# Causal attention layer followed by a RoPE attention and mixture-of-experts block

A Trainium2 kernel in raw Bass, and a series of changes to it. Each change is traced through the code, then its result is given.

For each of two batches the kernel runs a first attention layer (`S1`), then a 16-head rotary attention taken in pairs of heads (`PRO`, a seven-turn `BODY` loop, `LAST`), then a gated expert layer (`POST`). The sync engine loads weights and rows and stores `rows` to `out`; Pool splits attention weights and values into high and low parts; the scalar and vector engines evacuate PSUM and do norms, exponentials and splits; the tensor engine transposes and multiplies into the `ps_s`, `ps_t` and `ps_m` banks, each `product` being three matmuls summed in PSUM. Every engine runs its own batch loop. Apart from the setup semaphores `const_ld` and `const_done`, order between engines comes from semaphores wrapped in `Count`, which never fall: `Where.wait` computes the value to wait for from the batch, the section, the turn of the loop and an event index `n`, where `n = -1` means everything before the section (in `BODY`, before that turn). A `lead` of one step, declared for some counts and added once before the loops, keeps their `n = -1` targets in the first batch's `S1` at one step instead of zero.

## The inputs

The reference program's inputs, by name, type and shape:

~~~text
L0_attn_x: float32 [2, 1024, 256]
L0_attn_qkv: float32 [256, 768]
L0_attn_o_proj: float32 [256, 256]
L0_attn_gamma: float32 [256]
L0_attn_beta: float32 [256]
L0_ffn_wq: float32 [256, 2048]
L0_ffn_bq: float32 [2048]
L0_ffn_wk: float32 [256, 2048]
L0_ffn_bk: float32 [2048]
L0_ffn_wv: float32 [256, 2048]
L0_ffn_bv: float32 [2048]
L0_ffn_wo: float32 [2048, 256]
L0_ffn_bo: float32 [256]
L0_ffn_ln1_w: float32 [256]
L0_ffn_ln1_b: float32 [256]
L0_ffn_ln2_w: float32 [256]
L0_ffn_ln2_b: float32 [256]
L0_ffn_w_gate: float32 [256, 4]
L0_ffn_we1: float32 [4, 256, 256]
L0_ffn_be1: float32 [4, 256]
L0_ffn_we2: float32 [4, 256, 256]
L0_ffn_be2: float32 [4, 256]
~~~

## The kernel

This version passes the check below. Parts that the changes do not touch are left out, as marked.

~~~python
from contextlib import ExitStack
import numpy as np
import concourse.bass as bass
from concourse import mybir
F32 = mybir.dt.float32
F32R = mybir.dt.float32r
BF16 = mybir.dt.bfloat16
ALU = mybir.AluOpType
ACT = mybir.ActivationFunctionType
AX = mybir.AxisListType
P = 128
BATCH, T, D = 2, 1024, 256
NT = T // P
KD = D // P
HEADS, HD = 16, 128
PAIRS = HEADS // 2
EXPERTS, INNER = 4, 256
EPS = 1e-5
CH = 512
NC = T // CH
TC = CH // P
MASKED = -1e30
S1_SCALE = 1.0 / 16.0
HEAD_SCALE = float(1.0 / np.sqrt(HD))
THETA = 10000.0
SECTIONS = ("S1", "PRO", "BODY", "LAST", "POST")
TG0 = [0, 1, 2, 3, 4, 6, 8, 10]
TG = [[i + 1] if i < 4 else [4, i - 3] for i in range(NT)]
NTG = 12
KEYS = [[(0, 256)], [(0, 256)], [(0, 384)], [(0, 512)],
        [(0, 512), (512, 256)], [(0, 512), (512, 256)], [(0, 512), (512, 384)], [(0, 512), (512, 512)]]
QK = [("qk", h, n) for h in range(2) for n in range(4)]
def _att(h, v):
    pv = lambda c: [("pv", x, c) for x in ((0, 1) if h is None else (h,))]
    wo = lambda c: [("wo", h, c, g) for g in range(2)]
    return pv(0) + wo(0) + [("v", x) for x in v[:1]] + pv(1) + [("v", x) for x in v[1:]] + wo(1)
SHARED = {
    "S1": QK + [("v", g) for g in range(4)] + _att(None, []),
    "PRO": QK[:4] + [("v", g) for g in range(4)],
    "BODY": QK[4:] + _att(0, [0, 1]) + QK[:4] + _att(1, [2, 3]),
    "LAST": QK[4:] + _att(0, []) + _att(1, []),
    "POST": [("mid", n) for n in range(2 * 2 * EXPERTS)],
}
class Count:
    def __init__(self, sem, s1=0, pro=0, body=0, last=0, post=0, step=1, lead=0):
        self.sem, self.body, self.step, self.lead = sem, body, step, lead
        n = dict(zip(SECTIONS, (s1, pro, body * (PAIRS - 1), last, post)))
        self.first = {s: sum(n[x] for x in SECTIONS[:k]) for k, s in enumerate(SECTIONS)}
        self.batch = sum(n.values())
class Where:
    def __init__(self, eng, b, section, it=0):
        self.eng, self.b, self.section, self.it, self.known = eng, b, section, it, {}
    def wait(self, count, n):
        key = (count.batch * count.step, count.body * count.step)
        if key not in self.known:
            turns = self.it * key[1] if self.section == "BODY" else 0
            self.known[key] = self.eng.snap(self.b * key[0] + turns)
        self.eng.wait_ge(count.sem, self.known[key] + (count.lead + count.first[self.section] + n + 1) * count.step)
    def lead(self, *counts):
        for count in counts:
            self.eng.sem_inc(count.sem, count.lead * count.step)
    def place(self, use):
        return SHARED[self.section].index(use)
def build(nc, A):
    with ExitStack() as ctx:
        def sb(name, shape, dt=F32):
            return ctx.enter_context(nc.sbuf_tensor(name, shape, dt))
        def counted(name, **n):
            return Count(ctx.enter_context(nc.semaphore(name)), **n)
        def sem(name):
            return ctx.enter_context(nc.semaphore(name))
        ps_s = ctx.enter_context(nc.psum_tensor("ps_s", [P, 4, 512], F32))
        ps_t = ctx.enter_context(nc.psum_tensor("ps_t", [P, 2, 512], F32))
        ps_m = ctx.enter_context(nc.psum_tensor("ps_m", [P, 2, 512], F32))
        ident = sb("ident", [P, P])
        ident_bf = sb("ident_bf", [P, P], BF16)
        mask = sb("mask", [P, P])
        mask_bf = sb("mask_bf", [P, P], BF16)
        minus_half = sb("minus_half", [P, NT])
# ... lines 80 to 140 left out
        e21 = sb("e21", [P, NT, 1])
        comb = sb("comb", [P, NT, EXPERTS])
        const_ld = sem("const_ld")
        const_done = sem("const_done")
        x_ld = counted("x_ld", s1=2, step=16)
        norm_step = counted("norm_step", s1=3, pro=6, post=6)
        norm_rstd = counted("norm_rstd", s1=1, pro=2, post=2)
        norm_rows = counted("norm_rows", s1=8, pro=16, post=16)
        norm_T = counted("norm_T", s1=4, pro=4, post=4)
        norm_f = counted("norm_f", s1=4, pro=4, post=4)
        norm_hi = counted("norm_hi", s1=4, pro=4, post=4)
        norm_lo = counted("norm_lo", s1=4, pro=4, post=4)
        added = counted("added", pro=2, post=1)
        qk_ld = [counted("qkA_ld", s1=2, pro=4, body=4, step=16),
                 counted("qkB_ld", s1=2, pro=4, body=4, step=16)]
        v_ld = counted("v_ld", s1=1, pro=2, body=2, step=16)
        wo_ld = [counted("woA_ld", s1=1, pro=1, body=1, step=16),
                 counted("woB_ld", s1=1, body=1, last=1, step=16)]
        qk_w = [counted("qkA_w", lead=1, s1=2, pro=2, body=2), counted("qkB_w", lead=1, s1=2, pro=2, body=2)]
        v_w = counted("v_w", lead=1, s1=2, pro=2, body=2)
        wo_w = [counted("woA_w", lead=1, s1=2, pro=2, body=2), counted("woB_w", lead=1, s1=2, body=2, last=2)]
        qk_mm = counted("qk_mm", lead=1, s1=8, pro=4, body=8, last=4)
        s1_hi = counted("s1_hi", s1=8)
        s1_lo = counted("s1_lo", s1=8)
        qb_done = counted("qb_done", pro=4, body=8, last=4)
        swapped = [counted("swap_even", pro=4, body=8, last=4, step=16),
                   counted("swap_odd", pro=4, body=8, last=4, step=16)]
        rot_done = counted("rot_done", pro=4, body=8, last=4)
        cos_done = counted("cos_done", pro=4, body=8, last=4)
        rope_done = counted("rope_done", pro=4, body=8, last=4)
        qk_hi_done = counted("qk_hi_done", pro=4, body=8, last=4)
        qk_lo_done = counted("qk_lo_done", pro=4, body=8, last=4)
        v_mm = counted("v_mm", lead=1, s1=4, pro=4, body=4)
        v_staged = counted("v_staged", s1=4, pro=4, body=4)
        v_split = [counted("vA_split", s1=8, pro=8, body=8), counted("vB_split", s1=8, body=8, last=8)]
        s_mm = counted("s_mm", s1=8, body=16, last=16)
        max_done = counted("max_done", s1=8, body=16, last=16)
        exp_done = counted("exp_done", s1=8, body=16, last=16)
        t_mm = counted("t_mm", s1=12, body=24, last=24)
        t_hi = counted("t_hi", s1=12, body=24, last=24)
        t_lo = counted("t_lo", s1=12, body=24, last=24)
        pv_mm = counted("pv_mm", s1=4, body=4, last=4)
        o_hi = counted("o_hi", s1=4, body=4, last=4)
        o_lo = counted("o_lo", s1=4, body=4, last=4)
        rinv_done = counted("rinv_done", s1=2, body=4, last=4)
        wo_mm = counted("wo_mm", lead=1, s1=4, body=8, last=8)
        acc_done = counted("acc_done", s1=4, body=8, last=8)
        we_ld = counted("we_ld", last=1, post=1, step=16)
        we_hi = counted("we_hi", last=1, post=1)
        we_lo = counted("we_lo", lead=1, last=1, post=1)
        be2_ld = counted("be2_ld", post=1, step=16)
        gate_mm = counted("gate_mm", post=1)
        gate_in = counted("gate_in", post=2)
        gate_exp = counted("gate_exp", post=2)
        GATE_LINKS = 23
        gate_link = counted("gate_link", post=GATE_LINKS)
        mid_mm = counted("mid_mm", post=16)
        gelu_done = counted("gelu_done", post=16)
        mid_hi = counted("mid_hi", post=16)
        mid_lo = counted("mid_lo", post=16)
        out_mm = counted("out_mm", post=16)
        mixed = counted("mixed", post=16)
        bias2 = counted("bias2", post=8)
        stored = counted("stored", lead=1, post=1, step=16)
        block = ctx.enter_context(nc.Block())
        SETUP_DMAS = 11
        @block.sync
        def _(sp):
            w_attn = A["L0_attn_qkv"]
            def first_loads():
                for dst, src in ((cos_t[:, :], A["rope_cos"]), (sin_t[:, :], A["rope_sin"])):
                    sp.dma_start(dst, src).then_inc(const_ld, 16)
                with nc.allow_non_contiguous_dma(reason="a few short vectors, once"):
                    for m, name in enumerate(("attn_gamma", "ffn_ln1_w", "ffn_ln2_w")):
                        sp.dma_start(ln_w[:, m, :], A["L0_" + name].rearrange("(k p) -> p k", p=P)).then_inc(const_ld, 16)
                    for m, name in enumerate(("attn_beta", "ffn_ln1_b", "ffn_ln2_b")):
                        sp.dma_start(ln_b[:, m, :], A["L0_" + name].rearrange("(k p) -> p k", p=P)).then_inc(const_ld, 16)
                    sp.dma_start(be1[:, :, :].rearrange("p e i -> p (e i)"),
                                 A["L0_ffn_be1"].rearrange("e (i p) -> p (e i)", p=P)).then_inc(const_ld, 16)
                    sp.dma_start(w_gate[:, :, :], A["L0_ffn_w_gate"].rearrange("(k p) e -> p k e", p=P)).then_inc(const_ld, 16)
                    sp.dma_start(bo[:, 0, :], A["L0_ffn_bo"].partition_broadcast(P)).then_inc(const_ld, 16)
            def at(offset):
                return offset if isinstance(offset, int) else sp.snap(offset)
            def load_qk(w, h, head):
                cols = bass.ds(at(head * HD), HD)
                w.wait(qk_w[h], -1)
                sp.dma_start(wqk_st[:, h, 0], A["L0_ffn_wq"][:, cols].rearrange("(k p) n -> p k n", p=P)).then_inc(qk_ld[h].sem, 16)
                sp.dma_start(wqk_st[:, h, 1], A["L0_ffn_wk"][:, cols].rearrange("(k p) n -> p k n", p=P)).then_inc(qk_ld[h].sem, 16)
                sp.dma_start(bqk_st[:, h, 0:1], A["L0_ffn_bq"][cols].unsqueeze(1)).then_inc(qk_ld[h].sem, 16)
                sp.dma_start(bqk_st[:, h, 1:2], A["L0_ffn_bk"][cols].unsqueeze(1)).then_inc(qk_ld[h].sem, 16)
            def load_v(w, pair):
                cols = bass.ds(at(pair * 2 * HD), 2 * HD)
                w.wait(v_staged, -1)
                sp.dma_start(wv_st[:, :, :], A["L0_ffn_wv"][:, cols].rearrange("(k p) n -> p k n", p=P)).then_inc(v_ld.sem, 16)
                sp.dma_start(bv[:, 0, :], A["L0_ffn_bv"][cols].partition_broadcast(P)).then_inc(v_ld.sem, 16)
            def load_wo(w, h, head):
                rows_ = bass.ds(at(head * HD), HD)
                w.wait(wo_w[h], -1)
                sp.dma_start(wo_st[:, h, :], A["L0_ffn_wo"][rows_, :]).then_inc(wo_ld[h].sem, 16)
            def swap(w, g):
                w.wait(qb_done, g)
                r = g % 2
                half = HD // 2
                sp.dma_start(qs[0:half, r, :], qb[half:HD, r, :]).then_inc(swapped[r].sem, 16)
                sp.dma_start(qs[half:HD, r, :], qb[0:half, r, :]).then_inc(swapped[r].sem, 16)
            first_loads()
            Where(sp, 0, "S1").lead(stored)
            with sp.Fori(0, BATCH) as b:
                w = Where(sp, b, "S1")
                b = sp.snap(b)
                x_rows = A["L0_attn_x"][bass.ds(b, 1)].rearrange("o (t p) d -> p (o t) d", p=P)
                w.wait(we_lo, -1)
                sp.dma_start(stage[:, :, :], x_rows).then_inc(x_ld.sem, 16)
                for h in range(2):
                    w.wait(qk_w[h], -1)
                    for j in range(2):
                        cols = slice(j * D + h * HD, j * D + (h + 1) * HD)
                        sp.dma_start(wqk_st[:, h, j], w_attn[:, cols].rearrange("(k p) n -> p k n", p=P)).then_inc(qk_ld[h].sem, 16)
                w.wait(v_w, -1)
                sp.dma_start(wv_st[:, :, :], w_attn[:, 2 * D:3 * D].rearrange("(k p) n -> p k n", p=P)).then_inc(v_ld.sem, 16)
                for h in range(2):
                    w.wait(wo_w[h], -1)
                    sp.dma_start(wo_st[:, h, :], A["L0_attn_o_proj"][h * P:(h + 1) * P, :]).then_inc(wo_ld[h].sem, 16)
                w.wait(v_split[1], 7)
                sp.dma_start(stage[:, :, :], x_rows).then_inc(x_ld.sem, 16)
                w = Where(sp, b, "PRO")
                load_qk(w, 0, 0)
                load_v(w, 0)
                load_wo(w, 0, 0)
                load_qk(w, 1, 1)
                for g in range(4):
                    swap(w, g)
                with sp.Fori(0, PAIRS - 1) as it:
                    w = Where(sp, b, "BODY", it)
                    swap(w, 0)
                    swap(w, 1)
                    load_v(w, it + 1)
                    load_wo(w, 1, it * 2 + 1)
                    load_qk(w, 0, it * 2 + 2)
                    swap(w, 2)
                    swap(w, 3)
                    swap(w, 4)
                    swap(w, 5)
                    load_wo(w, 0, it * 2 + 2)
                    load_qk(w, 1, it * 2 + 3)
                    swap(w, 6)
                    swap(w, 7)
                w = Where(sp, b, "LAST")
                swap(w, 0)
                swap(w, 1)
                load_wo(w, 1, HEADS - 1)
                swap(w, 2)
                swap(w, 3)
                w.wait(v_split[1], 7)
                sp.dma_start(stage[:, :, :].rearrange("p (e k) n -> p e k n", k=KD),
                             A["L0_ffn_we1"].rearrange("e (k p) n -> p e k n", p=P)).then_inc(we_ld.sem, 16)
                w = Where(sp, b, "POST")
                w.wait(we_lo, -1)
                sp.dma_start(stage[:, :, :].rearrange("p (e k) n -> p e k n", k=KD),
                             A["L0_ffn_we2"].rearrange("e (k p) n -> p e k n", p=P)).then_inc(we_ld.sem, 16)
                w.wait(rope_done, -1)
                sp.dma_start(be2[:, :, :], A["L0_ffn_be2"].partition_broadcast(P)).then_inc(be2_ld.sem, 16)
                out_rows = A["out"][bass.ds(b, 1)].rearrange("o (t p) d -> p (o t) d", p=P)
                w.wait(norm_rows, 15)
                sp.dma_start(out_rows, rows[:, :, :]).then_inc(stored.sem, 16)
            sp.wait_ge(stored.sem, 16 * (stored.lead + BATCH))
        @block.gpsimd
        def _(pool):
            pool.memset(ident[:, :], 0.0)
            pool.memset(mask[:, :], 0.0)
            pool.memset(minus_half[:, :], -0.5)
            pool.memset(ones[:, :, :], 1.0)
            pool.memset(bias_scale[:, 0:1], HEAD_SCALE)
            pool.memset(bias_scale[:, 1:2], 1.0)
            pool.memset(beats[:, :, :, :], 0.0)
            pool.memset(pT_hi[:, NT - 1, 2 * P:3 * P].bitcast(F32), 0.0)
            pool.memset(pT_lo[:, NT - 1, 2 * P:3 * P].bitcast(F32), 0.0).then_inc(const_done, 1)
            pool.wait_ge(const_done, 1)
            pool.affine_select(out=ident[:, :], in_=ident[:, :], compare_op=ALU.not_equal, fill=1.0,
                               base=0, pattern=[[-1, P]], channel_multiplier=1)
            pool.affine_select(out=mask[:, :], in_=mask[:, :], compare_op=ALU.is_ge, fill=MASKED,
                               base=0, pattern=[[-1, P]], channel_multiplier=1).then_inc(const_done, 1)
            pool.wait_ge(const_done, 2)
            pool.tensor_copy(ident_bf[:, :], ident[:, :])
            pool.tensor_copy(mask_bf[:, :], mask[:, :]).then_inc(const_done, 1)
            def norm_power(w, n):
                w.wait(norm_step, 3 * n + 2)
                pool.tensor_tensor(rstd[:, :], var[:, :], minus_half[:, :], ALU.pow).then_inc(norm_rstd.sem, 1)
            def split(w, hi, lo, src, count, n):
                one = ones[:, :, :] if len(src.shape) == 3 else ones[:, :, 0]
                pool.tensor_tensor(hi, src, one.to_broadcast(src.shape), ALU.mult).then_inc(count.sem, 1)
                w.wait(count, n)
                pool.tensor_tensor(lo, src, hi.bitcast(F32), ALU.subtract).then_inc(count.sem, 1)
            def split_qk(w, h, k, last_dma, use):
                w.wait(qk_ld[h], last_dma)
                w.wait(qk_mm, use)
                if w.section != "S1":
                    pool.tensor_tensor(bqk[:, h, :], bqk_st[:, h, :], bias_scale[:, :], ALU.mult)
                flat = "p j k n -> p (j k n)"
                split(w, wqk_hi[:, h].rearrange(flat), wqk_lo[:, h].rearrange(flat),
                      wqk_st[:, h].rearrange(flat), qk_w[h], 2 * k)
            def split_v_weights(w, last_dma, use):
                w.wait(v_ld, last_dma)
                w.wait(v_mm, use)
                flat = "p k n -> p (k n)"
                split(w, wv_hi[:, :, :].rearrange(flat), wv_lo[:, :, :].rearrange(flat),
                      wv_st[:, :, :].rearrange(flat), v_w, 0)
            def split_wo(w, h, use):
                w.wait(wo_ld[h], 0)
                w.wait(wo_mm, use)
                split(w, wo_hi[:, h], wo_lo[:, h], wo_st[:, h], wo_w[h], 0)
            def split_values(w, h, g, k):
                w.wait(v_staged, g)
                tiles, cols = slice(2 * k, 2 * k + 2), slice(h * HD, (h + 1) * HD)
                split(w, v_hi[:, tiles, cols], v_lo[:, tiles, cols], stage[:, tiles, cols], v_split[h], 2 * k)
            def rotate(w, g, c):
                w.wait(swapped[g % 2], g // 2 * 2 + 1)
                if w.section != "PRO" or g >= 2:
                    w.wait(rope_done, g - 2)
                pool.tensor_tensor(rot[:, g % 2, :], qs[:, g % 2, :], sin_t[:, c * CH:(c + 1) * CH],
                                   ALU.mult).then_inc(rot_done.sem, 1)
            def low_qk(w, g, h):
                w.wait(qk_hi_done, g)
                hi, lo = ((q_hi, q_lo), (k_hi, k_lo))[g % 4 // 2]
                cols = slice(g % 2 * CH, (g % 2 + 1) * CH)
                pool.tensor_tensor(lo[:, h, cols], roped[:, g % 2, :], hi[:, h, cols].bitcast(F32),
                                   ALU.subtract).then_inc(qk_lo_done.sem, 1)
            def rope(w, g, h):
                for k in range(5):
                    if k < 4:
                        rotate(w, g + k, k % 2)
                    if k:
                        low_qk(w, g + k - 1, h)
            def low_expert(w, n):
                w.wait(we_hi, 0)
                lo = (q_lo, k_lo)[n]
                hi = (q_hi, k_hi)[n]
                pool.tensor_tensor(lo[:, :, :].rearrange("p h n -> p (h n)"), stage[:, :, :].rearrange("p t n -> p (t n)"),
                                   hi[:, :, :].rearrange("p h n -> p (h n)").bitcast(F32),
                                   ALU.subtract).then_inc(we_lo.sem, 1)
            Where(pool, 0, "S1").lead(*qk_w, v_w, *wo_w, we_lo)
            with pool.Fori(0, BATCH) as b:
                w = Where(pool, b, "S1")
                norm_power(w, 0)
                split_qk(w, 0, 0, 1, -1)
                split_qk(w, 1, 0, 1, -1)
                split_v_weights(w, 0, -1)
                split_wo(w, 0, -1)
                split_wo(w, 1, -1)
                for k in range(4):
                    for h in range(2):
                        split_values(w, h, k, k)
                w = Where(pool, b, "PRO")
                split_qk(w, 0, 0, 3, -1)
                split_v_weights(w, 1, -1)
                norm_power(w, 0)
                norm_power(w, 1)
                split_wo(w, 0, -1)
                rope(w, 0, 0)
# ... lines 400 to 403 left out
                split_qk(w, 1, 0, 3, -1)
                with pool.Fori(0, PAIRS - 1) as it:
                    w = Where(pool, b, "BODY", it)
                    rope(w, 0, 1)
                    w.wait(pv_mm, -1)
# ... lines 409 to 420 left out
                    split_values(w, 0, 3, 3)
                w = Where(pool, b, "LAST")
                rope(w, 0, 1)
                w.wait(pv_mm, -1)
# ... lines 425 to 427 left out
                low_expert(w, 0)
                w = Where(pool, b, "POST")
                norm_power(w, 0)
                low_expert(w, 1)
# ... lines 432 to 437 left out
        def _(act):
            act.wait_ge(const_ld, 16 * SETUP_DMAS)
            def norm_affine(w, m):
                for u in range(4):
                    w.wait(norm_T, u)
                    c, k = u // 2, u % 2
                    act.activation(hf[:, k, c, :], ps_s[:, u, :], ACT.Identity, bias=ln_b[:, m, k:k + 1],
                                   scale=ln_w[:, m, k:k + 1]).then_inc(norm_f.sem, 1)
            def high_qk_s1(w, n):
                w.wait(qk_mm, n)
                hi = (q_hi, k_hi)[n % 4 // 2]
                act.activation(hi[:, n // 4, n % 2 * CH:(n % 2 + 1) * CH], ps_m[:, n % 2, :], ACT.Identity,
                               scale=S1_SCALE if n % 4 < 2 else 1.0).then_inc(s1_hi.sem, 1)
            def add_bias(w, g, h):
                w.wait(qk_mm, g)
                if w.section != "PRO" or g >= 2:
                    w.wait(rope_done, g - 2)
                j = g % 4 // 2
                act.activation(qb[:, g % 2, :], ps_m[:, w.place(("qk", h, g % 4)) % 2, :], ACT.Identity,
                               bias=bqk[:, h, j:j + 1], scale=(HEAD_SCALE, 1.0)[j]).then_inc(qb_done.sem, 1)
            def high_qk(w, g, h):
                w.wait(rope_done, g)
                hi = (q_hi, k_hi)[g % 4 // 2]
                act.activation(hi[:, h, g % 2 * CH:(g % 2 + 1) * CH], roped[:, g % 2, :],
                               ACT.Copy).then_inc(qk_hi_done.sem, 1)
            def exponent(w, n, i, a):
                w.wait(max_done, n)
                if i >= 2:
                    w.wait(t_mm, (n - i) // 8 * NTG + TG0[i - 1] - 1)
                elif w.section != "S1":
                    w.wait(t_mm, (n - i) // 8 * NTG - (1 if i else 3))
                k = (i + 1) * P
                act.activation(prob[:, i % 2, 0:k], ps_s[:, :, :].rearrange("p a n -> p (a n)")[:, i % 2 * T:i % 2 * T + k],
                               ACT.Exp, bias=nmax[:, a, i:i + 1], accum_out=rsum[:, a, i:i + 1]).then_inc(exp_done.sem, 1)
            def high_p(w, t0, i):
                for j, size in enumerate(TG[i]):
                    n = t0 + TG0[i] + j
                    w.wait(t_mm, n)
                    first = 4 * j + (4 if i < 4 else 0)
                    act.activation(pT_hi[:, first:first + size, i % 4 * P:(i % 4 + 1) * P],
                                   ps_t[:, n % 2, 0:size * P].rearrange("p (j q) -> p j q", q=P),
                                   ACT.Copy).then_inc(t_hi.sem, 1)
            def high_o(w, n, h, use):
                w.wait(pv_mm, n)
                act.activation(oT_hi[:, h, :], ps_m[:, w.place(use) % 2, :], ACT.Copy).then_inc(o_hi.sem, 1)
# ... lines 483 to 498 left out
            def high_expert(w, n):
                w.wait(we_ld, 0)
                if n == 0:
                    w.wait(s_mm, 15)
                hi = (q_hi, k_hi)[n]
                act.activation(hi[:, :, :].rearrange("p h n -> p (h n)"), stage[:, :, :].rearrange("p t n -> p (t n)"),
                               ACT.Copy).then_inc(we_hi.sem, 1)
# ... lines 506 to 542 left out
        def _(dve):
# ... lines 544 to 560 left out
            def split_norm(w):
                for u in range(4):
                    c, k = u // 2, u % 2
                    w.wait(norm_f, u)
                    dve.tensor_copy(hT_hi[:, k, c * CH:(c + 1) * CH], hf[:, k, c, :]).then_inc(norm_hi.sem, 1)
                for u in range(4):
                    c, k = u // 2, u % 2
                    w.wait(norm_hi, u)
                    dve.tensor_tensor(hT_lo[:, k, c * CH:(c + 1) * CH], hf[:, k, c, :],
                                      hT_hi[:, k, c * CH:(c + 1) * CH].bitcast(F32), ALU.subtract).then_inc(norm_lo.sem, 1)
            def low_qk_s1(w, n):
                w.wait(s1_hi, n)
                hi, lo = ((q_hi, q_lo), (k_hi, k_lo))[n % 4 // 2]
                cols = slice(n % 2 * CH, (n % 2 + 1) * CH)
                dve.scalar_tensor_tensor(lo[:, n // 4, cols], ps_m[:, n % 2, :], S1_SCALE if n % 4 < 2 else 1.0,
                                         hi[:, n // 4, cols].bitcast(F32), ALU.mult,
                                         ALU.subtract).then_inc(s1_lo.sem, 1)
            def stage_values(w, g):
                w.wait(v_mm, g)
                src = ps_m[:, w.place(("v", g)) % 2, :].rearrange("p (t n) -> p t n", n=D)
                dst = stage[:, 2 * g:2 * g + 2, :]
                if w.section == "S1":
                    dve.tensor_copy(dst, src).then_inc(v_staged.sem, 1)
                else:
                    dve.tensor_tensor(dst, src, bv[:, :, :].to_broadcast([P, 2, D]), ALU.add).then_inc(v_staged.sem, 1)
            def rotate(w, g, c):
                w.wait(qb_done, g)
                if w.section != "PRO" or g >= 2:
                    w.wait(qk_lo_done, g - 2)
                dve.tensor_tensor(roped[:, g % 2, :], qb[:, g % 2, :], cos_t[:, c * CH:(c + 1) * CH],
                                  ALU.mult).then_inc(cos_done.sem, 1)
                w.wait(rot_done, g)
                w.wait(cos_done, g)
                dve.tensor_tensor(roped[:, g % 2, :], roped[:, g % 2, :], rot[:, g % 2, :],
                                  ALU.add).then_inc(rope_done.sem, 1)
            def row_max(w, n, i, a):
                w.wait(s_mm, n)
                k = (i + 1) * P
                dve.tensor_reduce(nmax[:, a, i:i + 1], ps_s[:, :, :].rearrange("p a n -> p (a n)")[:, i % 2 * T:i % 2 * T + k],
                                  AX.X, ALU.max, negate=True).then_inc(max_done.sem, 1)
            def low_p(w, t0, i):
                for j, size in enumerate(TG[i]):
                    n = t0 + TG0[i] + j
                    w.wait(t_hi, n)
                    first = 4 * j + (4 if i < 4 else 0)
                    part = (slice(None), slice(first, first + size), slice(i % 4 * P, (i % 4 + 1) * P))
                    dve.tensor_tensor(pT_lo[part], ps_t[:, n % 2, 0:size * P].rearrange("p (j q) -> p j q", q=P),
                                      pT_hi[part].bitcast(F32), ALU.subtract).then_inc(t_lo.sem, 1)
            def low_o(w, n, h, use):
                w.wait(o_hi, n)
                dve.tensor_tensor(oT_lo[:, h, :], ps_m[:, w.place(use) % 2, :], oT_hi[:, h, :].bitcast(F32),
                                  ALU.subtract).then_inc(o_lo.sem, 1)
            def accumulate(w, a, c, wo0, r0, use, base):
# ... lines 614 to 616 left out
                for g in range(2):
                    n = wo0 + 2 * c + g
                    w.wait(wo_mm, n)
                    if w.section != "S1":
                        w.wait(acc_done, n - 4)
# ... lines 622 to 626 left out
                    last.then_inc(acc_done.sem, 1)
            def attention(w, a, n0, t0, pv0, wo0, r0, outs, use, rope_of, values, base, ahead):
                for i in range(NT):
                    if i + 1 < NT:
# ... lines 631 to 652 left out
                def link(ins):
                    ins.then_inc(gate_link.sem, 1)
                    w.wait(gate_link, links[0])
                    links[0] += 1
# ... lines 657 to 687 left out
            def high_mid(w, n):
                w.wait(gelu_done, n)
                if n >= 4:
                    w.wait(out_mm, 2 * (n // 2 - 2) + 1)
                dve.tensor_copy(pT_hi[:, n % 4, :], gelu[:, n % 2, :]).then_inc(mid_hi.sem, 1)
# ... lines 693 to 710 left out
            with dve.Fori(0, BATCH) as b:
                w = Where(dve, b, "S1")
                w.wait(x_ld, 0)
                w.wait(stored, -1)
                norm(w, 0, stage, rows)
                split_norm(w)
# ... lines 717 to 764 left out
        def _(pe):
            pe.wait_ge(const_done, 3)
            pe.wait_ge(const_ld, 16 * SETUP_DMAS)
            def product(out, lhs, rhs, first, last):
                for k, (x, y) in enumerate(((0, 0), (0, 1), (1, 0))):
                    ins = pe.matmul(out, lhs[x], rhs[y], start=first and k == 0, stop=last and k == 2)
                return ins
            def norm_transpose(w, first_row):
                for u in range(4):
                    c, k = u // 2, u % 2
                    w.wait(norm_rows, first_row + TC * (c + 1) - 1)
                    for t in range(TC):
                        last = pe.transpose(ps_s[:, u, t * P:(t + 1) * P], rows[:, TC * c + t, k * P:(k + 1) * P], ident[:, :])
                    last.then_inc(norm_T.sem, 1)
            def shared_bank(w, use):
                n = w.place(use)
                if n >= 2:
                    w.wait(*free_of(w, n - 2))
                elif w.section in ("BODY", "LAST"):
                    w.wait(acc_done, n - 2)
                return ps_m[:, n % 2, :]
            def free_of(w, n):
                use = SHARED[w.section][n]
                kind = use[0]
                before = sum(u[0] == kind for u in SHARED[w.section][:n])
                if kind == "qk":
                    return (s1_lo if w.section == "S1" else qb_done), before
                return {"v": v_staged, "pv": o_lo, "wo": acc_done, "mid": gelu_done}[kind], before
            def project_qk(w, n, h, g):
                out = shared_bank(w, ("qk", h, g))
                j, c = g // 2, g % 2
                for k in range(KD):
                    last = product(out, (wqk_hi[:, h, j, k, :], wqk_lo[:, h, j, k, :]),
                                   (hT_hi[:, k, c * CH:(c + 1) * CH], hT_lo[:, k, c * CH:(c + 1) * CH]),
                                   k == 0, k == KD - 1)
                last.then_inc(qk_mm.sem, 1)
            def project_v(w, g):
                out = shared_bank(w, ("v", g))
                for t in range(2):
                    rows_ = slice((2 * g + t) * P, (2 * g + t + 1) * P)
                    for k in range(KD):
                        last = product(out[:, t * D:(t + 1) * D], (hT_hi[:, k, rows_], hT_lo[:, k, rows_]),
                                       (wv_hi[:, k, :], wv_lo[:, k, :]), k == 0, k == KD - 1)
                last.then_inc(v_mm.sem, 1)
            def scores(w, n, i, halves):
                if w.section != "S1" or i >= 2:
                    w.wait(exp_done, n - 2)
                tile = slice(i * P, (i + 1) * P)
                for piece, (k0, width) in enumerate(KEYS[i]):
# ... lines 814 to 819 left out
                    if diagonal:
                        last = pe.matmul(bank[:, i * P - k0:(i + 1) * P - k0], ident_bf[:, :], mask_bf[:, :],
                                         start=False, stop=True)
                last.then_inc(s_mm.sem, 1)
            def transposes(w, n, t0, i):
                w.wait(exp_done, n)
                for j, size in enumerate(TG[i]):
                    m = t0 + TG0[i] + j
                    if w.section != "S1" or m >= 2:
                        w.wait(t_lo, m - 2)
                    for k in range(size):
                        block_ = 4 * j + k
                        last = pe.transpose(ps_t[:, m % 2, k * P:(k + 1) * P],
                                            prob[:, i % 2, block_ * P:(block_ + 1) * P], ident[:, :])
                    last.then_inc(t_mm.sem, 1)
            def outputs(w, c, h, t0):
# ... lines 836 to 838 left out
                for j in range(tiles):
                    off = min(max(0, j - TC * c), 2) * P
                    slot = j + (4 if c == 0 else 0)
                    vals = slice(h * HD, (h + 1) * HD)
                    last = product(out[:, off:CH], (v_hi[:, j, vals], v_lo[:, j, vals]),
                                   (pT_hi[:, slot, off:CH], pT_lo[:, slot, off:CH]), j == 0, j == tiles - 1)
                last.then_inc(pv_mm.sem, 1)
            def out_project(w, c, halves, use, pv):
                for g in range(2):
                    out = shared_bank(w, ("wo", use, c, g))
                    if g == 0:
                        w.wait(o_lo, pv)
                    for t in range(2):
                        tile = slice((2 * g + t) * P, (2 * g + t + 1) * P)
                        for m, h in enumerate(halves):
                            last = product(out[:, t * D:(t + 1) * D], (oT_hi[:, h, tile], oT_lo[:, h, tile]),
                                           (wo_hi[:, h, :], wo_lo[:, h, :]), m == 0, m == len(halves) - 1)
                    last.then_inc(wo_mm.sem, 1)
            def attention(w, halves, use, n0, t0, pv0, fill, ends, ahead, v_ready, wo_ready):
                np_ = len(halves)
# ... lines 859 to 864 left out
                        fill(i)
                    if i == TC:
                        v_ready(0)
                        for h in halves:
                            outputs(w, 0, h, t0)
                    if i == TC + 1:
                        wo_ready()
                        out_project(w, 0, halves, use, pv0 + np_ - 1)
                    transposes(w, n0 + i, t0, i)
                if ends:
                    w.wait(v_w, 1)
                    project_v(w, ends[0])
                v_ready(1)
                for h in halves:
                    outputs(w, 1, h, t0)
                if ends:
                    project_v(w, ends[1])
                out_project(w, 1, halves, use, pv0 + 2 * np_ - 1)
            Where(pe, 0, "S1").lead(v_mm, qk_mm, wo_mm)
            with pe.Fori(0, BATCH) as b:
                w = Where(pe, b, "S1")
                norm_transpose(w, 0)
                w.wait(norm_lo, 3)
                for n in range(8):
                    if n % 4 == 0:
                        w.wait(qk_w[n // 4], 1)
                    project_qk(w, n, n // 4, n % 4)
                w.wait(v_w, 1)
                for g in range(4):
                    project_v(w, g)
                w.wait(s1_lo, 7)
                scores(w, 0, 0, (0, 1))
                def s1_values(c):
                    for h in range(2):
                        w.wait(v_split[h], 4 * c + 3)
                def s1_weights():
                    for h in range(2):
                        w.wait(wo_w[h], 1)
                attention(w, (0, 1), None, 0, 0, 0, None, (), None, s1_values, s1_weights)
                w = Where(pe, b, "PRO")
                norm_transpose(w, 8)
                w.wait(norm_lo, 3)
                w.wait(qk_w[0], 1)
                for g in range(4):
                    project_qk(w, g, 0, g)
                w.wait(v_w, 1)
                for g in range(4):
                    project_v(w, g)
                w.wait(qk_lo_done, 3)
                scores(w, 0, 0, (0,))
                def pair(w, more):
                    def fill_b(i):
                        if i == 0:
                            w.wait(qk_w[1], -1)
                        project_qk(w, i, 1, i)
                    def fill_a(i):
                        if i == 0:
                            w.wait(qk_w[0], 1)
                        project_qk(w, 4 + i, 0, i)
                    def scores_b():
                        w.wait(qk_lo_done, 3)
                        scores(w, 8, 0, (1,))
                    def scores_next():
                        w.wait(qk_lo_done, 7)
                        scores(w, 16, 0, (0,))
                    def values_a(c):
                        w.wait(v_split[0], -5 if c == 0 else -1)
                    attention(w, (0,), 0, 0, 0, 0, fill_b, (0, 1) if more else (), scores_b,
                              values_a, lambda: w.wait(wo_w[0], -1))
                    attention(w, (1,), 1, 8, NTG, 2, fill_a if more else None, (2, 3) if more else (),
                              scores_next if more else None,
                              lambda c: w.wait(v_split[1], 4 * c + 3), lambda: w.wait(wo_w[1], 1))
                with pe.Fori(0, PAIRS - 1) as it:
                    pair(Where(pe, b, "BODY", it), True)
                pair(Where(pe, b, "LAST"), False)
                w = Where(pe, b, "POST")
                norm_transpose(w, 0)
                w.wait(norm_lo, 3)
                for t in range(NT):
                    for k in range(KD):
                        last = pe.matmul(ps_t[:, 0, t * EXPERTS:(t + 1) * EXPERTS],
                                         hf[:, k, t // TC, t % TC * P:(t % TC + 1) * P], w_gate[:, k, :],
                                         start=(k == 0), stop=(k == KD - 1))
# ... lines 948 to 950 left out
                def expert_in(u):
                    c, e = u // EXPERTS, u % EXPERTS
                    for i in range(2):
                        out = shared_bank(w, ("mid", 2 * u + i))
                        for k in range(KD):
                            last = product(out, [x[:, 2 * e + k, i * P:(i + 1) * P] for x in we1],
                                           (hT_hi[:, k, c * CH:(c + 1) * CH], hT_lo[:, k, c * CH:(c + 1) * CH]),
                                           k == 0, k == KD - 1)
                        last.then_inc(mid_mm.sem, 1)
                def expert_out(u):
                    e = u % EXPERTS
                    w.wait(mid_lo, 2 * u + 1)
                    for g in range(2):
# ... lines 964 to 973 left out
                        last.then_inc(out_mm.sem, 1)
                w.wait(we_lo, -1)
                expert_in(0)
                for u in range(8):
                    if u < 7:
                        expert_in(u + 1)
                    if u == 0:
                        w.wait(we_lo, 0)
                    expert_out(u)
_INS = ["L0_attn_x", "L0_attn_qkv", "L0_attn_o_proj", "L0_attn_gamma", "L0_attn_beta", "L0_ffn_wq", "L0_ffn_bq",
        "L0_ffn_wk", "L0_ffn_bk", "L0_ffn_wv", "L0_ffn_bv", "L0_ffn_wo", "L0_ffn_bo", "L0_ffn_ln1_w", "L0_ffn_ln1_b",
        "L0_ffn_ln2_w", "L0_ffn_ln2_b", "L0_ffn_w_gate", "L0_ffn_we1", "L0_ffn_be1", "L0_ffn_we2", "L0_ffn_be2"]
def _rope_tables():
    inv = (np.float32(1.0) / np.float32(THETA) ** (np.arange(0, HD, 2, dtype=np.float32) / np.float32(HD))).astype(np.float32)
    angle = np.concatenate([inv, inv])[:, None] * np.arange(T, dtype=np.float32)[None, :]
    sign = np.where(np.arange(HD) < HD // 2, -1.0, 1.0).astype(np.float32)[:, None]
    return np.cos(angle).astype(np.float32), (np.sin(angle) * sign).astype(np.float32)
def kernel(**inputs):
# ... lines 992 to 996 left out
    for name, a in [(n, inputs[n]) for n in _INS] + [("rope_cos", cos), ("rope_sin", sin)]:
        a = np.ascontiguousarray(a)
        arrays[f"in_{name}"] = a
        dram[name] = nc.dram_tensor(f"in_{name}", a.shape, mybir.dt.from_np(a.dtype), kind="ExternalInput").ap()
    dram["out"] = nc.dram_tensor("out_rows", (BATCH, T, D), F32, kind="ExternalOutput").ap()
# ... lines 1002 to 1005 left out
~~~

## The check

Each version is built for the chip and then run in the instruction-level simulator with its race detector on. The run must end, and the outputs must be finite and agree with the reference within bounds. A version can fail by a data race (a PSUM bank conflict among them), a semaphore race, a deadlock, NaN or inf, wrong values, a read of memory that it has not written, or a refusal by the build. The simulator fills memory that was never written with NaN and refuses most reads of bytes that still belong to an earlier tile.

## Change 1, to the kernel above

~~~diff
--- before.py
+++ after.py
@@ -244,7 +244,6 @@
                 sp.dma_start(qs[0:half, r, :], qb[half:HD, r, :]).then_inc(swapped[r].sem, 16)
                 sp.dma_start(qs[half:HD, r, :], qb[0:half, r, :]).then_inc(swapped[r].sem, 16)
             first_loads()
-            Where(sp, 0, "S1").lead(stored)
             with sp.Fori(0, BATCH) as b:
                 w = Where(sp, b, "S1")
                 b = sp.snap(b)
~~~

The change removes the line by which the sync engine raises `stored` by 16 once before its batch loop; `stored` keeps `lead=1`. Two things are to be checked: whether the vector engine's `w.wait(stored, -1)` in the first batch can be met before any output store has been issued, and whether the stores of both batches bring `stored` to the value that the closing `sp.wait_ge` asks for.

`stored` is declared with `lead=1`, `post=1`, `step=16`. In `S1` of batch 0, `w.wait(stored, -1)` therefore asks for `(1 + 0 - 1 + 1) * 16` = 16. With the removed line gone, the increment left is `then_inc(stored.sem, 16)` on the output store, in sync's `POST`.

Before that store sync must pass `w.wait(v_split[1], 7)` in `S1`, which needs 8 increments from Pool's `split_values`. Those follow `w.wait(v_staged, g)`; `v_staged` is raised in the vector engine's `stage_values`, after `v_mm` from `project_v`. The tensor engine reaches `project_v` only past `norm_transpose`, which waits on `norm_rows` for `rows`, and past `w.wait(norm_lo, 3)`. Both `norm(w, 0, stage, rows)` and `split_norm(w)`, which raises `norm_lo`, stand behind the vector engine's wait on `stored`. The circle closes with `stored` at 0 against 16.

At the second place two stores give 32, while `16 * (stored.lead + BATCH)` is 48. That wait is short too, but sync never leaves its first batch, so the kernel deadlocks at the vector engine's wait.

Verdict: it deadlocks.

Result: the version deadlocked.

~~~text
DeadlockException: Deadlock detected!
simulate(): machine quiescent with 31 timeline(s) still parked — deadlock:
  core 0 I-1805: parked on SemWait { wait: SyncWait { sync_type: semaphore, id: 163, ant_name: Some("stored"), wait_mode: sem_ge_reg, wait_value: None, wait_reg: Some("DVE_tmp_1802") }, receive_overhead_ns: 7 }
  core 0 I-1806: parked on DeviceAcquire { device: Engine { engine: DVE, component: WAIT_STAGE }, role: OTHER, parts: DeviceParts { mask: 65535, mode: 0 } }
  core 0 I-1807: parked on DeviceAcquire { device: Engine { engine: DVE, component: WAIT_STAGE }, role: OTHER, parts: DeviceParts { mask: 65535, mode: 0 } }
  core 0 I-1808: parked on DeviceAcquire { device: Engine { engine: DVE, component: WAIT_STAGE }, role: OTHER, parts: DeviceParts { mask: 65535, mode: 0 } }
[cut]
~~~

## Change 2, to the kernel above

~~~diff
--- before.py
+++ after.py
@@ -55,10 +55,7 @@
         if key not in self.known:
             turns = self.it * key[1] if self.section == "BODY" else 0
             self.known[key] = self.eng.snap(self.b * key[0] + turns)
-        self.eng.wait_ge(count.sem, self.known[key] + (count.lead + count.first[self.section] + n + 1) * count.step)
-    def lead(self, *counts):
-        for count in counts:
-            self.eng.sem_inc(count.sem, count.lead * count.step)
+        self.eng.wait_ge(count.sem, self.known[key] + (count.first[self.section] + n + 1) * count.step)
     def place(self, use):
         return SHARED[self.section].index(use)
 def build(nc, A):
@@ -156,10 +153,10 @@
         v_ld = counted("v_ld", s1=1, pro=2, body=2, step=16)
         wo_ld = [counted("woA_ld", s1=1, pro=1, body=1, step=16),
                  counted("woB_ld", s1=1, body=1, last=1, step=16)]
-        qk_w = [counted("qkA_w", lead=1, s1=2, pro=2, body=2), counted("qkB_w", lead=1, s1=2, pro=2, body=2)]
-        v_w = counted("v_w", lead=1, s1=2, pro=2, body=2)
-        wo_w = [counted("woA_w", lead=1, s1=2, pro=2, body=2), counted("woB_w", lead=1, s1=2, body=2, last=2)]
-        qk_mm = counted("qk_mm", lead=1, s1=8, pro=4, body=8, last=4)
+        qk_w = [counted("qkA_w", s1=2, pro=2, body=2), counted("qkB_w", s1=2, pro=2, body=2)]
+        v_w = counted("v_w", s1=2, pro=2, body=2)
+        wo_w = [counted("woA_w", s1=2, pro=2, body=2), counted("woB_w", s1=2, body=2, last=2)]
+        qk_mm = counted("qk_mm", s1=8, pro=4, body=8, last=4)
         s1_hi = counted("s1_hi", s1=8)
         s1_lo = counted("s1_lo", s1=8)
         qb_done = counted("qb_done", pro=4, body=8, last=4)
@@ -170,7 +167,7 @@
         rope_done = counted("rope_done", pro=4, body=8, last=4)
         qk_hi_done = counted("qk_hi_done", pro=4, body=8, last=4)
         qk_lo_done = counted("qk_lo_done", pro=4, body=8, last=4)
-        v_mm = counted("v_mm", lead=1, s1=4, pro=4, body=4)
+        v_mm = counted("v_mm", s1=4, pro=4, body=4)
         v_staged = counted("v_staged", s1=4, pro=4, body=4)
         v_split = [counted("vA_split", s1=8, pro=8, body=8), counted("vB_split", s1=8, body=8, last=8)]
         s_mm = counted("s_mm", s1=8, body=16, last=16)
@@ -183,11 +180,11 @@
         o_hi = counted("o_hi", s1=4, body=4, last=4)
         o_lo = counted("o_lo", s1=4, body=4, last=4)
         rinv_done = counted("rinv_done", s1=2, body=4, last=4)
-        wo_mm = counted("wo_mm", lead=1, s1=4, body=8, last=8)
+        wo_mm = counted("wo_mm", s1=4, body=8, last=8)
         acc_done = counted("acc_done", s1=4, body=8, last=8)
         we_ld = counted("we_ld", last=1, post=1, step=16)
         we_hi = counted("we_hi", last=1, post=1)
-        we_lo = counted("we_lo", lead=1, last=1, post=1)
+        we_lo = counted("we_lo", last=1, post=1)
         be2_ld = counted("be2_ld", post=1, step=16)
         gate_mm = counted("gate_mm", post=1)
         gate_in = counted("gate_in", post=2)
@@ -201,7 +198,7 @@
         out_mm = counted("out_mm", post=16)
         mixed = counted("mixed", post=16)
         bias2 = counted("bias2", post=8)
-        stored = counted("stored", lead=1, post=1, step=16)
+        stored = counted("stored", post=1, step=16)
         block = ctx.enter_context(nc.Block())
         SETUP_DMAS = 11
         @block.sync
@@ -244,7 +241,6 @@
                 sp.dma_start(qs[0:half, r, :], qb[half:HD, r, :]).then_inc(swapped[r].sem, 16)
                 sp.dma_start(qs[half:HD, r, :], qb[0:half, r, :]).then_inc(swapped[r].sem, 16)
             first_loads()
-            Where(sp, 0, "S1").lead(stored)
             with sp.Fori(0, BATCH) as b:
                 w = Where(sp, b, "S1")
                 b = sp.snap(b)
@@ -303,7 +299,7 @@
                 out_rows = A["out"][bass.ds(b, 1)].rearrange("o (t p) d -> p (o t) d", p=P)
                 w.wait(norm_rows, 15)
                 sp.dma_start(out_rows, rows[:, :, :]).then_inc(stored.sem, 16)
-            sp.wait_ge(stored.sem, 16 * (stored.lead + BATCH))
+            sp.wait_ge(stored.sem, 16 * BATCH)
         @block.gpsimd
         def _(pool):
             pool.memset(ident[:, :], 0.0)
@@ -378,7 +374,6 @@
                 pool.tensor_tensor(lo[:, :, :].rearrange("p h n -> p (h n)"), stage[:, :, :].rearrange("p t n -> p (t n)"),
                                    hi[:, :, :].rearrange("p h n -> p (h n)").bitcast(F32),
                                    ALU.subtract).then_inc(we_lo.sem, 1)
-            Where(pool, 0, "S1").lead(*qk_w, v_w, *wo_w, we_lo)
             with pool.Fori(0, BATCH) as b:
                 w = Where(pool, b, "S1")
                 norm_power(w, 0)
@@ -880,7 +875,6 @@
                 if ends:
                     project_v(w, ends[1])
                 out_project(w, 1, halves, use, pv0 + 2 * np_ - 1)
-            Where(pe, 0, "S1").lead(v_mm, qk_mm, wo_mm)
             with pe.Fori(0, BATCH) as b:
                 w = Where(pe, b, "S1")
                 norm_transpose(w, 0)
~~~

The change removes `lead` from all waits and counts, along with the increments of `sp`, `pool` and `pe` before their loops. Two things are to be checked: whether each `n = -1` wait in `S1` on those counts asks for zero in the first batch and the previous batch's full total in the second, and whether the final `sp.wait_ge` on `stored` is reached exactly when both output stores have landed.

In `S1`, `Where.wait` now asks for `b * batch * step` plus `(first + n + 1) * step`, and `first["S1"]` is 0. With `n = -1` the second term is 0, so batch 0 asks for 0, which a fresh semaphore meets. Nothing has used `stage`, the weight buffers or `rows` before then, so there is nothing to wait for.

In batch 1 the targets are the totals of batch 0: 2 for `we_lo`; 18 for each of `qk_w`, `v_w` and `wo_w`, as in 2 + 2 + 7 * 2; 36 for `v_mm`; 72 for `qk_mm`, as 8 + 4 + 56 + 4; 68 for `wo_mm`; 16 for `stored`. Each old target was higher by one lead, and each semaphore has lost that same lead, so waits at other indices mark the same events.

The stores are the remaining increments of `stored`, 16 per batch, and `16 * BATCH` is 32. The Trainium skill's DMA page says that only the full 16 means all data has landed, so 32 takes both stores complete. The closing wait returns exactly then.

Verdict: it passes the check.

Result: the version passed the check.

## Change 3, to the kernel above

~~~diff
--- before.py
+++ after.py
@@ -303,7 +303,7 @@
                 out_rows = A["out"][bass.ds(b, 1)].rearrange("o (t p) d -> p (o t) d", p=P)
                 w.wait(norm_rows, 15)
                 sp.dma_start(out_rows, rows[:, :, :]).then_inc(stored.sem, 16)
-            sp.wait_ge(stored.sem, 16 * (stored.lead + BATCH))
+            sp.wait_ge(stored.sem, 16 * BATCH)
         @block.gpsimd
         def _(pool):
             pool.memset(ident[:, :], 0.0)
~~~

The change lowers the sync engine's closing wait on `stored` from `16 * (stored.lead + BATCH)` to `16 * BATCH`, leaving the initial `lead(stored)` in place. Two things are to be checked: whether `stored` can reach the new value only after the last batch's store from `rows` has landed in `out`, and whether anything after that wait holds the kernel's end until that DMA completes.

`Where(sp, 0, "S1").lead(stored)` still adds 16 before the loop, and each of the two output stores adds 16 on completion. `stored` thus goes 16, 32, 48, and the store of the last batch is what carries it from 32 to 48. The closing wait now asks for `16 * BATCH` = 32, which is the lead plus the first store.

That value is already there before the second store is even issued. In batch 1 the vector engine's `w.wait(stored, -1)` asks for `1 * 16 + (1 + 0 - 1 + 1) * 16` = 32 before it starts the norm into `rows`, and the second store comes later still, behind `w.wait(norm_rows, 15)` in `POST`. The closing wait passes with that DMA in flight.

After it the sync engine's function ends. The vector engine's waits on `stored` ask for 16 and 32, so they order nothing after the last step to 48. A DMA runs independently of the queue that issued it, so the program can end with that increment unawaited and batch 1 of `out` possibly incomplete: a semaphore race on `stored`.

Verdict: it fails with a semaphore race.

Result: the version failed with a semaphore race.

~~~text
SemaphoreRace: The program ends on core 0 but no engine of the core is ordered after these semaphore increments. Wait for each on core 0 before the program ends (a plain Pool drain also waits for Pool's own DMAs):
  semaphore $163 stored: SP (I-297) (incremented it to 48)
~~~
